# A change to a kernel

A Trainium2 kernel in raw Bass. Each change is traced through the code before it is run; then its result is given, and at the end why.

## The inputs

From the reference program:

~~~python
kernel_name = 'mk_early_fusion_embed_d1_tok_img256_r4_73974f'
~~~

The reference program's inputs, by name, type and shape:

~~~text
x: float32 [64, 64, 64, 3]
x_txt: int32 [64, 77]
L0_tok_fc0_w: float32 [3, 32]
L0_tok_fc0_b: float32 [32]
L0_tok_ln0_g: float32 [32]
L0_tok_ln0_b: float32 [32]
L0_tok_w1r: float32 [4, 32, 32, 12, 12]
L0_tok_w1i: float32 [4, 32, 32, 12, 12]
L0_tok_w2r: float32 [4, 32, 32, 12, 12]
L0_tok_w2i: float32 [4, 32, 32, 12, 12]
L0_tok_conv_w: float32 [4, 32, 32]
L0_tok_conv_b: float32 [4, 32]
L0_tok_ln_g: float32 [4, 32]
L0_tok_ln_b: float32 [4, 32]
L0_tok_fc1_w: float32 [32, 128]
L0_tok_fc1_b: float32 [128]
L0_tok_fc2_w: float32 [128, 64]
L0_tok_fc2_b: float32 [64]
L0_tok_fc3_w: float32 [64, 1]
L0_tok_fc3_b: float32 [1]
L0_txt_token_emb: float32 [8000, 64]
L0_txt_instr_emb: float32 [1024, 64]
L0_txt_arg_emb: float32 [1024, 64]
L0_txt_gamma: float32 [64]
L0_txt_beta: float32 [64]
L0_attn_W_qkv: float32 [192, 64]
L0_attn_W_proj: float32 [64, 64]
L0_attn_b_proj: float32 [64]
L0_attn_temperature: float32 [1]
L0_ffn_route_id: int32 [64]
L0_ffn_Wi: float32 [128, 64]
L0_ffn_bi: float32 [128]
L0_ffn_Wr: float32 [2, 16, 128, 128]
L0_ffn_br: float32 [2, 16, 128]
L0_ffn_Ws: float32 [2, 1, 128, 128]
L0_ffn_bs: float32 [2, 1, 128]
L0_ffn_Wo: float32 [64, 128]
L0_ffn_bo: float32 [64]
~~~

## The kernel

This version passes the check below. Parts that the changes do not touch are left out, as marked.

~~~python
import numpy as np
import concourse.bass as bass
from concourse import mybir
from contextlib import ExitStack, nullcontext
F32 = mybir.dt.float32
I32 = mybir.dt.int32
ALU = mybir.AluOpType
ACT = mybir.ActivationFunctionType
AX = mybir.AxisListType
IMGS, Y, X, C = 64, 64, 64, 32
PAIRS = IMGS // 2
KX, KYH = 12, 12
KY = 2 * KYH
MODES = KYH * KX
LAYERS = 4
CH = C // 2
STEM = 0
COUPLES = PAIRS // 2
TRIG = 2 * KX
EPS = 1e-5
# ... lines 21 to 27 stand in the diff
def at_least(eng, sem, value):
    if isinstance(value, int) and value <= 0:
        return
    eng.wait_ge(sem, value)
def waits_apart(eng, passed):
    eng.sem_inc(passed, 1)
def couple(step, i, per, pairs=2):
    for p in range(pairs):
        for j in range(per):
            step(i, p, j)
def each_step(eng, step, drain, per):
    couple(step, 0, per)
    couple(step, 1, per)
    with eng.Fori(2, COUPLES - 1) as i:
        couple(step, i, per)
    couple(step, COUPLES - 1, per)
    couple(step, COUPLES, per, drain)
def behind(i, p, j, lag, per):
    n, j = divmod(per * p + j - lag, per)
    i, p = i + n // 2, n % 2
    if isinstance(i, int) and not 0 <= i < COUPLES:
        return None
    return i, p, j
def token_network(nc, t, tokens):
    with ExitStack() as ctx:
# ... lines 53 to 57 left out
        g_dram = nc.dram_tensor("g_scratch", [KY, 2, IMGS, 2, 6 * CH * 2], F32).ap()
        wsb = sb("wsb", [128, MODES, 2, C])
# ... lines 60 to 73 left out
        sums, root, inv, step = ([sb(f"{n}{h}", [128, 2, 16]) for h in range(2)] for n in ("sums", "root", "inv", "step"))
# ... lines 75 to 85 left out
        a1 = sb("a1", [128, 4, 512])
        a2 = [sb(f"a2{k}", [128, 2, 512]) for k in range(2)]
        a2h = [a2, [sb(f"a2h{k}", [128, 2, 512]) for k in range(2)]]
        hst = [wsb[:, 16 * p:16 * p + 16].rearrange("p m s c -> p (m s c)") for p in range(2)]
        ident = sb("ident", [128, 128])
        d1 = sb("d1", [128, 2, 2 * KX, 2])
        cy = sb("cy", [128, KY])
        gbx = sb("gbx", [128, LAYERS, 2, C])
# ... lines 94 to 97 left out
        cw = sb("cw", [128, LAYERS, 2 * C])
        cwm = sb("cwm", [128, LAYERS, 2])
        cwl = sb("cwl", [128, 2 * C])
        cb = sb("cb", [64, LAYERS, C])
        cbm = sb("cbm", [64, LAYERS])
# ... lines 103 to 118 left out
        fc3b = sb("fc3b", [128, 1])
        state = sb("state", [128, TXT], I32)
        idx = sb("idx", [128, 3, TH], I32)
        emb = sb("emb", [128, TH, 64])
        txt_gb = sb("txt_gb", [128, 2, 64])
        tstat = sb("tstat", [128, TH])
        tmhalf = sb("tmhalf", [128, TH])
        PAD = 64
# ... lines 127 to 137 stand in the diff
        def main_ps(s, h, u):
            return ps[:, u if is_last(s) else 2 * h + u, :]
        def quad_ps(h):
            return ps[:, h, 0:128]
        t_mid, t_last = ps[:, 4, :], ps[:, 2, :]
        z_mid, z_last = [ps[:, 5 + c, :] for c in range(2)], [ps[:, 6 + c, 0:128] for c in range(2)]
        x_ps = ps[:, 6, 0:2 * MODES]
        a_ps = ps[:, 7, 0:8 * TRIG * 2]
# ... lines 146 to 152 left out
        passed = sem("passed")
# ... lines 154 to 191 left out
        mix_ready = sem("mix_ready")
# ... lines 193 to 205 left out
        idx_ready = sem("idx_ready")
        gathered = sem("gathered")
        tnorm = sem("tnorm")
        trstd_ready = sem("trstd_ready")
        txt_out = sem("txt_out")
        block = ctx.enter_context(nc.Block())
        loads = [(wgram, t["fc0g"]), (pick, t["pick"]), (f0x, t["fc0x"]), (cb, t["conv_b"]), (cw, t["conv_w"]), (gbx, t["gbx"]), (lnp, t["lnp"]), (stem_gb, t["stem_gb"]),
                 (ident, t["ident"]), (d1, t["d1"]), (cy, t["cy"])]
# ... lines 214 to 220 stand in the diff
            return s * PAIRS + g
        def where(i, p, h, lag):
            c = behind(i, p, h, lag, 2)
            return c and (2 * c[0] + c[1], c[2])
        def stored(eng, s, e):
            at_least(eng, g_out[e % ROWBUFS], 32 * (KY // 2 // ROWBUFS * (s - 1) + e // ROWBUFS))
        def by_group(bank):
            return bank.rearrange("i (a s g c) -> i g s a c", s=2, g=2, c=CH)
        def load_rows(eng, b, g, c):
            src = g_dram[:, c, bass.ds(2 * g, 2)].rearrange("k m b n -> k (m b n)")
            eng.dma_start(gin[64 * c:64 * c + KY].rearrange("k m s a c -> k (m s a c)"), src).then_inc(gt_in[b], 16)
            for n in range(2):
                eng.dma_start(gin[64 * c + 32:64 * c + 32 + KY, :, n].rearrange("k m a c -> k m (a c)"),
                              src.rearrange("k (m s n) -> k m s n", m=4, s=2)[:, :, 1 - n]).then_inc(gt_in[b], 16)
        def store_rows(eng, s, e, j):
            for b in range(2):
                eng.wait_ge(gs_ready[b], KY // 2 * (s - 1) + e + 1)
            waits_apart(eng, passed)
# ... lines 239 to 241 left out
        def all_stored(eng, s):
            for n in range(ROWBUFS):
                eng.wait_ge(g_out[n], 32 * (KY // 2 // ROWBUFS) * s)
            waits_apart(eng, passed)
# ... lines 246 to 252 left out
        def _(sp):
            for dst, src in loads:
                sp.dma_start(dst[:], src[:]).then_inc(const_in, 16)
# ... lines 256 to 267 left out
            for dst, src in late_loads:
                sp.dma_start(dst[:], src[:]).then_inc(late_in, 16)
            for dst, name in ((state[:], "state"), (pos, "pos"), (txt_gb[:], "txt_gb")):
                sp.dma_start(dst, t[name]).then_inc(txt_in, 16)
            sp.wait_ge(zeroed, 1)
            def load_w(s, i):
                if not (isinstance(i, int) and i == 0 and isinstance(s, int) and s == 0):
                    sp.wait_ge(w_cent, s * COUPLES + i)
                    waits_apart(sp, passed)
# ... lines 277 to 280 left out
            def store_h(s, g, h):
                sp.wait_ge(hc_ready, 4 * rank(s, g) + 2 * h + 2)
                waits_apart(sp, passed)
# ... lines 284 to 287 left out
            def stem_step(i, p, h):
                g = 2 * i + p
                if behind(i, p, h, 0, 2):
                    if p == 0 and h == 0:
                        load_w(0, i)
                    if h == 1 and (nxt := behind(i, p, 0, -4, 2)):
                        sp.wait_ge(main_ready, 2 * rank(0, g) + 2)
                        waits_apart(sp, passed)
                        load_x(nxt[0], nxt[1])
                if h == 0 and not (isinstance(i, int) and g == 0) and behind(i, p, h, 0, 2) and (nxt := behind(i, p, h, -2, 2)):
                    sp.wait_ge(norm_ready, 4 * g)
                    waits_apart(sp, passed)
# ... lines 300 to 306 left out
            def between(s, final):
                for h in range(2):
                    sp.wait_ge(h_out[h], 16 * PAIRS * s)
                waits_apart(sp, passed)
# ... lines 311 to 318 left out
                waits_apart(sp, passed)
                load_both(1 if final else 0, 1)
            def layer_pass(s):
                between(s, False)
                def step(i, p, h):
                    g = 2 * i + p
                    if p == 0 and h == 0 and behind(i, p, h, 0, 2):
                        load_w(s, i)
                    if nxt := where(i, p, h, -2):
                        sp.wait_ge(main_ready, 2 * rank(s, g) + h + 1)
                        waits_apart(sp, passed)
                        load_h(0, *nxt)
                    if h == 1 and behind(i, p, h, 0, 2) and (nxt := where(i, p, 0, -4)):
                        sp.wait_ge(gt_ready, rank(s, g) + 1 - PAIRS + 1)
                        waits_apart(sp, passed)
                        load_both(0, nxt[0])
                    if h == 0:
                        for lag in (3, 2):
                            if c := where(i, p, h, lag):
                                store_h(s, *c)
                each_step(sp, step, 2, 2)
            def last_pass(s):
                between(s, True)
                def step(i, p, h):
                    g = 2 * i + p
                    if behind(i, p, h, 0, 2) and (nxt := where(i, p, h, -4)):
                        if h == 0:
                            sp.wait_ge(gt_ready, rank(s, g) + 1 - PAIRS + 1)
                            waits_apart(sp, passed)
                            load_both(p, nxt[0])
                        sp.wait_ge(main_ready, 2 * rank(s, g) + h + 1)
                        waits_apart(sp, passed)
                        load_h(p, *nxt)
                    if h == 0 and (c := behind(i, p, 1, 4, 2)):
                        n = 2 * c[0] + c[1]
                        sp.wait_ge(hst_ready, 2 * n + 2)
                        waits_apart(sp, passed)
                        for m in range(2):
                            for k in range(2):
                                for u in range(2):
                                    row = 32 * (2 * k + u)
                                    sp.dma_start(
                                        tokens[bass.ds(2 * n + m, 1)].rearrange("a y x -> (a y) x")[0:Y]
                                        .rearrange("(e k u v) x -> k u v e x", k=2, u=2, v=2)[k, u],
                                        hst[c[1]][row:row + 2].rearrange("v (e m x) -> v m e x", m=2, x=64)[:, m]
                                        ).then_inc(tok_out[c[1]], 16)
                    if isinstance(i, int) and i == COUPLES - 1 and p == 0 and h == 0:
                        sp.wait_ge(tnorm, TNORM)
                        sp.dma_start(tokens[:, Y:Y + TH, :], emb[0:64]).then_inc(txt_out, 16)
                        sp.dma_start(tokens[:, Y + TH:TOK, :], emb[64:128, 0:TXT - TH]).then_inc(txt_out, 16)
                each_step(sp, step, 2, 2)
# ... lines 370 to 373 left out
            for p in range(2):
                sp.wait_ge(tok_out[p], 128 * COUPLES)
        @block.tensor
        def _(pe):
# ... lines 378 to 406 left out
            def conv(s, b, g, h):
                if is_last(s):
                    pe.wait_ge(h_in[b][h], 16 * ((LAYERS - 1) * PAIRS * (1 - b) + (g - b) // 2 + 1) if isinstance(g, int)
# ... lines 410 to 414 left out
                waits_apart(pe, passed)
# ... lines 416 to 424 left out
            def modes(z, b, k, col):
                for c in range(2):
                    for u in range(2):
                        rows = slice(64 * c, 64 * c + 64)
# ... lines 429 to 432 left out
            def i1(s, g, first, end):
                if first == 0:
                    pe.wait_ge(gt_ready, rank(s, g) - PAIRS + 1)
                    pe.wait_ge(x_ready, PAIRS * s if isinstance(g, int) and g < 3 else rank(s, g) - 2)
                    waits_apart(pe, passed)
# ... lines 438 to 441 left out
            def i1_last(b, g, h, e):
                if h == 0 and e == 0:
                    pe.wait_ge(gt_ready, rank(LAYERS, g) - PAIRS + 1)
                if isinstance(g, int):
                    at_least(pe, zl_ready, 8 * g + 4 * h + 2 * e)
                waits_apart(pe, passed)
# ... lines 448 to 536 left out
            def stem():
                def step(i, p, h):
                    if behind(i, p, h, 0, 2):
                        widen_stem(p, i, h)
                    if p == 1 and h == 1 and behind(i, p, h, 0, 2):
                        at_least(pe, x_ready, 2 * i - 1)
                        waits_apart(pe, passed)
                        keep_awake(xs_ps[:, 0, :], 112, 3)
                    if c := where(i, p, h, 3):
                        channels_out(*c)
                    if h == 1 and (c := behind(i, p, h, 2, 2)):
                        f1_x(c[1], 2 * c[0] + c[1])
                    if c := behind(i, p, h, 2, 2):
                        turn_x(c[1], 2 * c[0] + c[1], h)
                    if h == 0 and (c := where(i, p, h, 3)):
                        f2_x(c[0])
                    if h == 1 and (c := where(i, p, h, 4)):
                        modes_out(c[0])
# ... lines 555 to 614 left out
            def mix(s):
                before = KY // 2 * (s - 1)
                pe.wait_ge(x_ready, PAIRS * s)
                pe.wait_ge(w_cent, COUPLES * s)
                pe.wait_ge(hc_ready, 4 * PAIRS * s)
                waits_apart(pe, passed)
                for e in range(KY // 2):
                    if e >= 4:
                        for b in range(2):
                            pe.wait_ge(gs_ready[b], before + e - 3)
                        waits_apart(pe, passed)
# ... lines 626 to 633 left out
                    last.then_inc(mix_ready, 1)
                pe.wait_ge(gs_ready[0], before + KY // 2 - 3)
                waits_apart(pe, passed)
                keep_awake(ps[:, 0, :], 512, 6)
                for b in range(2):
                    pe.wait_ge(gs_ready[b], KY // 2 * s)
                waits_apart(pe, passed)
            def fc1_rows(g, h, k):
                n = 4 * g + 2 * h + k
                pe.wait_ge(hc_ready, 4 * PAIRS * LAYERS + n + 1)
                at_least(pe, a2_ready, n)
                pe.wait_ge(zl_ready, batches_before(g, h, k))
                for y in range(4):
                    rows = slice(32 * y, 32 * y + 32)
# ... lines 648 to 673 left out
            def last_pass(s):
                def step(i, p, h):
                    g = 2 * i + p
                    heads, c, nxt = where(i, p, h, 2), where(i, p, h, 1), where(i, p, h, -2)
                    for k in range(2):
                        if heads:
                            fc1_rows(*heads, k)
                        if k == 0 and behind(i, p, h, 0, 2):
                            widen(s, p, g, h)
                            conv(s, p, g, h)
                        if k == 1 and (d := where(i, p, h, 3)):
                            fc3_rows(*d)
                        if heads:
                            fc2_rows(*heads, k)
                        if nxt:
                            i1_last(1 - p, *nxt, k)
                        if c:
                            turn_last(*c, k)
                each_step(pe, step, 2, 2)
# ... lines 693 to 706 left out
        def _(act):
            act.wait_ge(const_in, NCONST)
            act.wait_ge(consts_ready, CONSTS)
            def square(s, g, h, u):
# ... lines 711 to 713 left out
                if is_last(s):
                    dst = sql[u][:, :, 0:C, :].rearrange("p v c r -> p v (c r)")
                else:
                    dst = sq[u][:, 0:C, :].rearrange("p (v c) n -> p v (c n)", v=2)
# ... lines 718 to 727 left out
            def hc_copy(s, g, h, k):
# ... lines 729 to 731 left out
                dst = ho[h][:, 4 * k:4 * k + 4].rearrange("p a n -> p (a n)")
# ... lines 733 to 735 left out
                else:
                    nc.scalar.copy(dst, t_mid).then_inc(hc_ready, 1)
# ... lines 738 to 740 left out
            def affine(g, h, k):
                act.wait_ge(t_ready, 4 * rank(LAYERS, g) + 2 * h + k + 1)
# ... lines 743 to 752 left out
            def x_copy(s, g):
                act.wait_ge(x_psr, rank(s, g) + 1)
                dst = xsb[:, :, bass.ds(2 * g, 2)]
                if s is STEM:
                    nc.scalar.activation(dst, xs_ps.rearrange("p m k -> p k m"), ACT.Copy, scale=stem_gb[:, 2:3]).then_inc(x_ready, 1)
                else:
                    nc.scalar.copy(dst, x_ps.rearrange("p (m k) -> p k m", m=2)).then_inc(x_ready, 1)
            def coefficients(s, g, n):
                if n == 0:
                    act.wait_ge(gt_in[0], 96 * (rank(s, g) - PAIRS + 1))
                dst, src = gt[0][:, :, :, n, :], gin[:, :, n].rearrange("k m a c -> k c m a")
                if n == 0:
                    nc.scalar.copy(dst, src)
                else:
                    nc.scalar.activation(dst, src, ACT.Copy, scale=side[:]).then_inc(gt_ready, 1)
# ... lines 768 to 781 left out
                def step(i, p, h):
                    g, out = 2 * i + p, where(i, p, h, 3)
                    if out:
                        hc_copy(STEM, *out, 0)
                    if behind(i, p, h, 0, 2):
                        stem_root(g, h)
                    if out:
                        hc_copy(STEM, *out, 1)
                    if h == 1 and (c := where(i, p, h, 2)):
                        ax_copy(c[0])
                    if c := where(i, p, h, 2):
                        hx_copy(*c)
                    if h == 0 and (c := where(i, p, h, 3)):
                        xk_copy(c[0])
                    if h == 1 and (c := where(i, p, h, 4)):
                        x_copy(STEM, c[0])
# ... lines 798 to 840 left out
            def mix(s):
                for e in range(KY // 2):
                    stored(act, s, e)
                    act.wait_ge(mix_ready, KY // 2 * (s - 1) + e + 1)
# ... lines 845 to 858 left out
            def gelu2(g, h, k):
                act.wait_ge(f2_psr, 4 * g + 2 * h + k + 1)
                at_least(act, f3_psr, 2 * g + h - 1)
                nc.scalar.activation(a2h[h][k][:], f2_ps, ACT.Gelu, bias=fc2b[:]).then_inc(a2_ready, 1)
            def last_pass(s):
                def step(i, p, h):
                    heads, c = where(i, p, h, 2), where(i, p, h, 1)
                    for k in range(2):
                        if heads:
                            gelu1(*heads, k)
                        if k == 0 and behind(i, p, h, 0, 2):
                            square(s, 2 * i + p, h, 0)
                            square(s, 2 * i + p, h, 1)
                        if heads:
                            gelu2(*heads, k)
                        if c:
                            affine(*c, k)
                each_step(act, step, 2, 2)
# ... lines 877 to 886 left out
            conv_weights(LAYERS)
            mix(LAYERS)
            for h in range(2):
                act.wait_ge(h_out[h], 16 * PAIRS * LAYERS)
            last_pass(LAYERS)
        @block.vector
        def _(dve):
            def text_rows():
                n = 0
                def link(*ins):
                    nonlocal n
                    for x in ins:
                        x.then_inc(scan, 1)
                    n += len(ins)
                    dve.wait_ge(scan, n)
                v = nc.vector
                link(*[v.memset(tile, 0.0) for tile in (*add, *top)], v.memset(idx[:], 0), v.memset(tmhalf[:], -0.5))
                dve.wait_ge(txt_in, 48)
                link(v.tensor_scalar(add[0][:, PAD + 1:], state[:, 0:TXT - 1], 5.0, None, ALU.is_equal))
                link(v.tensor_tensor(top[0][:, PAD:], add[0][:, PAD:], pos, ALU.mult))
                b = 0
                for d in (1, 2, 4, 8, 16, 32, 64):
                    link(v.tensor_tensor(add[1 - b][:, PAD:], add[b][:, PAD:], add[b][:, PAD - d:PAD - d + TXT], ALU.add),
                         v.tensor_tensor(top[1 - b][:, PAD:], top[b][:, PAD:], top[b][:, PAD - d:PAD - d + TXT], ALU.max))
                    b = 1 - b
                link(v.tensor_tensor(args, pos, top[b][:, PAD:], ALU.subtract))
                for half in range(2):
                    k, r, w = TH * half, slice(64 * half, 64 * half + 64), TH if half == 0 else TXT - TH
                    for m, src in enumerate((state[r, k:k + w], add[b][r, PAD + k:PAD + k + w], args[r, k:k + w])):
                        v.tensor_copy(idx[r, m, 0:w], src).then_inc(idx_ready, 1)
            def chained(n):
                def link(*ins):
                    nonlocal n
                    for x in ins:
                        x.then_inc(tnorm, 1)
# ... lines 922 to 951 stand in the diff
            small = [(cb[:], cbm[:], [64, LAYERS, C]),
                     (cw[:, 0:LAYERS - 1].rearrange("p l (c v) -> p l v c", v=2), cwm[:, 0:LAYERS - 1], [128, LAYERS - 1, 2, C]),
                     (cw[:, LAYERS - 1].rearrange("p (v c) -> p v c", v=2), cwm[:, LAYERS - 1], [128, 2, C]),
                     (wgram[:], wgm[:], [128, 1 + XCH, C]),
                     (f0x[:].rearrange("p w (a c b) -> p (w a) b c", a=2, b=2), f0xm[:], [128, 4, 2, C])]
            for n, (tile, mean, shape) in enumerate(small):
                nc.vector.tensor_reduce(mean, tile, axis=AX.X, op=ALU.add).then_inc(small_step, 1)
                dve.wait_ge(small_step, 2 * n + 1)
                nc.vector.tensor_scalar(mean, mean, 1.0 / C, None, ALU.mult).then_inc(small_step, 1)
                dve.wait_ge(small_step, 2 * n + 2)
                nc.vector.tensor_tensor(tile, tile, mean.unsqueeze(len(shape) - 1).to_broadcast(shape), ALU.subtract
# ... lines 963 to 965 left out
            nc.vector.tensor_tensor(gprod[:], wgram[:, 1:1 + XCH], wgram[:, 0:1].to_broadcast([128, XCH, C]), ALU.mult
                                    ).then_inc(small_step, 1)
            dve.wait_ge(small_step, steps + 1)
            nc.vector.tensor_reduce(gram[:], gprod[:], axis=AX.X, op=ALU.add).then_inc(small_step, 1)
            dve.wait_ge(small_step, steps + 2)
            nc.vector.tensor_tensor(gram[:], gram[:], pick[:, 32:32 + XCH], ALU.add).then_inc(small_step, 1)
            dve.wait_ge(small_step, steps + 3)
            wide = [128, 2, XCH, 16]
            nc.vector.tensor_tensor(quad[:], gram[:].unsqueeze(1).unsqueeze(3).to_broadcast(wide),
                                    pick[:, 0:32].rearrange("p (u n) -> p u n", u=2).unsqueeze(2).to_broadcast(wide), ALU.mult
# ... lines 976 to 979 left out
            for u in range(2):
                nc.vector.memset(sq[u][:, C:C + 1, :], C * EPS).then_inc(consts_ready, 1)
                nc.vector.memset(sql[u][:, :, C:C + 1, :], C * EPS).then_inc(consts_ready, 1)
            nc.vector.tensor_scalar(stem_gb[:, 3:4], stem_gb[:, 3:4], float(Y * X), None, ALU.mult).then_inc(consts_ready, 1)
            for gain in (gbx[:, :, 0, :], lnp[:, 0:1], stem_gb[:, 0:1], stem_gb[:, 2:3]):
                nc.vector.tensor_scalar(gain, gain, float(np.sqrt(C)), None, ALU.mult).then_inc(consts_ready, 1)
            nc.vector.memset(ps[:, 4:8, :], 0.0).then_inc(consts_ready, 1)
            dve.wait_ge(consts_ready, CONSTS - 1)
            nc.vector.tensor_scalar(cb[:], cb[:], float(Y * X), None, ALU.mult).then_inc(consts_ready, 1)
            dve.wait_ge(consts_ready, CONSTS)
            def reduce(s, g, h, u):
# ... lines 991 to 993 left out
                if is_last(s):
                    dst, src = var[u][:].rearrange("p (v r) -> p v r", v=2), sql[u][:].rearrange("p v c r -> p v r c")
                else:
                    dst, src = var[u][:], sq[u][:].rearrange("p c n -> p n c")
                nc.vector.tensor_reduce(dst, src, axis=AX.X, op=ALU.add).then_inc(var_ready, 1)
            def normalise(s, g, h, u):
# ... lines 1000 to 1009 left out
                nc.vector.tensor_tensor(by_px(zt[h][:, u]), by_px(main_ps(s, h, u)), scale, ALU.mult).then_inc(norm_ready, 1)
            def by_input(tile, h):
                return tile.rearrange("p u k v r -> p u (k v) r")[:, :, :, 8 * h:8 * h + 8]
            def quad_form(i, p, h):
                g = 2 * i + p
                q = 2 * g + h
                if h == 0:
                    dve.wait_ge(xp_in[p], 16 * (i + 1))
                dve.wait_ge(main_ready, q + 1)
                nc.vector.tensor_tensor(prod[h][:].rearrange("p u k (v r) -> p u (k v) r", v=2),
                                        quad_ps(h).rearrange("p (u k r) -> p u k r", u=2, r=8), by_input(xp[p], h), ALU.mult
                                        ).then_inc(prod_ready, 1)
                dve.wait_ge(prod_ready, q + 1)
                at_least(dve, root_ready, q - 1)
                nc.vector.tensor_reduce(sums[h][:], prod[h][:].rearrange("p u k n -> p u n k"), axis=AX.X, op=ALU.add
                                        ).then_inc(var_ready, 1)
                dve.wait_ge(var_ready, 2 * q + 1)
                nc.vector.tensor_scalar(sums[h][:], sums[h][:], C * EPS, None, ALU.max).then_inc(var_ready, 1)
            def stem_scale(g, h):
# ... lines 1029 to 1033 left out
                v.tensor_tensor(step[h][:], inv[h][:], inv[h][:], ALU.mult).then_inc(newton, 1)
                dve.wait_ge(newton, 4 * q + 2)
                v.scalar_tensor_tensor(step[h][:], step[h][:], -0.5, sums[h][:], ALU.mult, ALU.mult).then_inc(newton, 1)
                dve.wait_ge(newton, 4 * q + 3)
                v.scalar_tensor_tensor(inv[h][:], step[h][:], 1.5, inv[h][:], ALU.add, ALU.mult).then_inc(newton, 1)
            def stem_normalise(i, p, h):
# ... lines 1040 to 1044 left out
                for u in range(2):
                    part = (slice(None), u, slice(None), slice(None), slice(8 * h, 8 * h + 8))
                    nc.vector.tensor_tensor(hx[p][part], xp[p][part],
                                            inv[h][:, u].rearrange("p (v r) -> p v r", v=2).unsqueeze(1)
                                            .to_broadcast([128, XCH, 2, 8]), ALU.mult).then_inc(norm_ready, 1)
            def channels(s, which):
                return gbx[:, bass.ds(s, 1), which, :].rearrange("p a c -> p (a c)")
            def gain(s, g, h, u):
                z = zt[h][:, u].rearrange("p (c n) -> p c n", c=C)
                dve.wait_ge(norm_ready, 4 * rank(s, g) + 2 * h + u + 1)
                nc.vector.tensor_tensor(z, z, channels(s, 0).unsqueeze(2).to_broadcast([128, C, 16]), ALU.mult
                                        ).then_inc(gain_ready, 1)
            def bias(s, g, h, u):
                z = zt[h][:, u].rearrange("p (c n) -> p c n", c=C)
                dve.wait_ge(gain_ready, 4 * rank(s, g) + 2 * h + u + 1)
                nc.vector.tensor_tensor(z, z, channels(s, 1).unsqueeze(2).to_broadcast([128, C, 16]), ALU.add
# ... lines 1061 to 1071 left out
            def coefficients(b, g):
                dve.wait_ge(gt_in[b], 48 * (g - b) + 96 + 96 * (LAYERS - 1) * PAIRS * (1 - b))
                for n in range(2):
                    dst, src = gt[b][:, :, :, n, :], gin[:, :, n].rearrange("k m a c -> k c m a")
                    if n == 0:
                        nc.vector.tensor_copy(dst, src)
                    else:
                        nc.vector.tensor_scalar(dst, src, side[:], None, ALU.mult).then_inc(gt_ready, 1)
            def w_sum(s, i):
                dve.wait_ge(w_in, 16 * (COUPLES * s + i + 1))
                if not (isinstance(i, int) and i == 0 and s is STEM):
                    dve.wait_ge(w_cent, COUPLES * s + i)
                nc.vector.tensor_reduce(wmean[:], wsb[:, bass.ds(i * WCH, WCH)],
                                        axis=AX.X, op=ALU.add).then_inc(w_mean, 1)
            def stem():
# ... lines 1087 to 1098 stand in the diff
                    couple(step, i, 2)
                text_rows()
                with dve.Fori(2, COUPLES) as i:
                    couple(step, i, 2)
                couple(step, COUPLES, 2, 3)
            def layer(s):
                def even(i, p):
                    here, old = where(i, p, 0, 0), where(i, p, 0, 1)
# ... lines 1107 to 1138 left out
                each_step(dve, lambda i, p, h: odd(i, p) if h else even(i, p), 2, 2)
            def last_pass(s):
                def step(i, p, h):
                    c, nxt = where(i, p, h, 1), where(i, p, h, -2)
                    if c:
                        normalise(s, *c, 0)
                        normalise(s, *c, 1)
                    if behind(i, p, h, 0, 2):
                        reduce(s, 2 * i + p, h, 0)
                    if nxt:
                        z_copy_last(1 - p, *nxt, 0)
                    if behind(i, p, h, 0, 2):
                        reduce(s, 2 * i + p, h, 1)
                    if h == 1 and (soon := where(i, p, 0, -4)):
                        coefficients(p, soon[0])
                    if d := where(i, p, h, 3):
# ... lines 1155 to 1165 stand in the diff
                    at_least(dve, tok_out[b], 64 * (g - b))
                nc.vector.tensor_scalar(hst[b][:, 512 * h:512 * h + 512], f3_ps, fc3b[:], None, ALU.add).then_inc(hst_ready, 1)
            def mix(s):
                for e in range(KY // 2):
                    stored(dve, s, e)
                    dve.wait_ge(mix_ready, KY // 2 * (s - 1) + e + 1)
                    copy = nc.vector.tensor_copy(gs[e % ROWBUFS][:, :, 0], by_group(ps[:, 2 * (e % 4), 0:KX * C]))
                    if e == 0:
                        copy.then_inc(gs_part, 1)
                        dve.wait_ge(gs_part, s)
                        dc = gs[0][0:IMGS, :, 0, 0, 0, :]
                        copy = nc.vector.tensor_tensor(dc, dc, cb[:, bass.ds(s - 1, 1), :]
                                                       .rearrange("p a (g c) -> p (a g) c", g=2), ALU.add)
                    copy.then_inc(gs_ready[0], 1)
            stem()
            dve.wait_ge(x_ready, PAIRS)
            nc.vector.tensor_scalar(xsb[:, 0, :], xsb[:, 0, :], stem_gb[:, 3:4], None, ALU.add).then_inc(dc_ready, 1)
# ... lines 1183 to 1194 stand in the diff
                    z_copy_last(0, 0, h, e)
            coefficients(1, 1)
            last_pass(LAYERS)
        @block.gpsimd
        def _(pool):
            nc.gpsimd.memset(gin[:], 0.0).then_inc(zeroed, 1)
            pool.wait_ge(const_in, NCONST)
            pool.wait_ge(consts_ready, CONSTS)
            def rstds(s, g, h, u):
                pool.wait_ge(var_ready, 4 * rank(s, g) + 2 * h + u + 1)
                nc.gpsimd.tensor_tensor(rstd[u][:], var[u][:], mhalf[:], ALU.pow).then_inc(rstd_ready, 1)
            def w_centre(s, i):
                k = COUPLES * s + i
                chunk = wsb[:, bass.ds(i * WCH, WCH)]
                if s is STEM and isinstance(i, int) and i == 0:
                    pool.wait_ge(late_in, NLATE)
                pool.wait_ge(w_mean, k + 1)
                waits_apart(pool, passed)
                nc.gpsimd.tensor_scalar(wmean[:], wmean[:], 1.0 / C, None, ALU.mult).then_inc(w_sub, 1)
                pool.wait_ge(w_sub, 2 * k + 1)
                nc.gpsimd.tensor_tensor(chunk, chunk, wmean[:].unsqueeze(3).to_broadcast([128, WCH, 2, C]),
                                        ALU.subtract).then_inc(w_sub, 1)
                pool.wait_ge(w_sub, 2 * k + 2)
# ... lines 1218 to 1252 stand in the diff
HEADS, HD = 8, 8
HID, EXPERTS = 128, 16
QPAD = 160
assert 3 * BLK == TOK and KEY0[2] + KEYS == TOK
def attention_and_experts(nc, t, tokens, out):
    with ExitStack() as ctx:
        def sb(name, shape, dt=F32):
# ... lines 1260 to 1367 left out
        def at(i, p, b, lag):
# ... lines 1369 to 1372 left out
        def _(sp):
            for dst, name in loads:
                sp.dma_start(dst[:], t[name]).then_inc(t_const, 16)
# ... lines 1376 to 1382 left out
            for dst, name in expert_loads:
                sp.dma_start(dst[:], t[name]).then_inc(t_experts, 16)
            sp.wait_ge(t_setup, 4)
            def step(i, p, b):
                if b == 0 and at(i, p, 0, 0):
                    if not (isinstance(i, int) and i == 0):
                        sp.wait_ge(h1_ready, num(i, p) - 1)
                        waits_apart(sp, t_passed)
                    load(xr[p], i, p, xr_in[p])
                if b == 0 and at(i, p, 0, 0) and (c := at(i, p, 0, -6)):
                    sp.wait_ge(xn_ready, num(i, p) + 1)
                    waits_apart(sp, t_passed)
                    load(xs[p], c[0], c[1], xs_in[p])
                if b == 0 and (c := at(i, p, 0, 9)):
                    sp.wait_ge(fin_ready, num(c[0], c[1]) + 1)
                    waits_apart(sp, t_passed)
                    for m in range(2):
                        sp.dma_start(out[bass.ds(2 * num(c[0], c[1]) + m, 1)].rearrange("a (b r) d -> (a r) b d", b=3),
                                     fin[c[1]][64 * m:64 * m + BLK]).then_inc(fin_out[c[1]], 16)
            each_step(sp, step, 3, 3)
            for p in range(2):
                sp.wait_ge(fin_out[p], 32 * COUPLES)
        @block.tensor
        def _(pe):
# ... lines 1407 to 1409 left out
            def front1(i, p):
# ... lines 1411 to 1413 left out
                waits_apart(pe, t_passed)
# ... lines 1415 to 1431 left out
            def scores(i, p, b):
# ... lines 1433 to 1437 left out
                waits_apart(pe, t_passed)
                for h in range(2):
                    for m in range(2):
                        rows = slice(64 * h, 64 * h + 64)
# ... lines 1442 to 1466 left out
            def back_o(i, p):
                g = num(i, p)
                pe.wait_ge(osb_ready, g + 1)
                pe.wait_ge(q_ready, min(g + 3, PAIRS) if isinstance(g, int) else g + 3)
                waits_apart(pe, t_passed)
# ... lines 1472 to 1479 left out
            def back_y(i, p):
# ... lines 1481 to 1483 left out
                waits_apart(pe, t_passed)
# ... lines 1485 to 1593 left out
            def step(i, p, b):
                here, prev, old = at(i, p, 0, 0), at(i, p, 0, 3), at(i, p, 0, 6)
                nxt = here and at(i, p, 0, -3)
                if c := at(i, p, b, 1):
                    pT_copy(*c)
                if b == 0 and nxt:
                    xT_copy(*nxt[0:2])
                if b == 0 and old:
                    yT_copy(*old[0:2])
                if b == 1 and prev:
                    oT_copy(*prev[0:2])
                if b == 1 and old:
                    relu_layer(old[0], old[1], 0)
                if here:
                    exp(i, p, b)
                if b == 0 and nxt:
                    qk_copy(*nxt[0:2])
                if b == 0 and old:
                    relu_in(*old[0:2])
                if b == 1 and nxt:
                    v_copy(*nxt[0:2])
                if b == 1 and old:
                    relu_layer(old[0], old[1], 1)
            each_step(act, step, 2, 3)
        @block.vector
        def _(dve):
# ... lines 1620 to 1631 left out
            nc.vector.tensor_scalar(hmask[:], hmask[:], temp[:], None, ALU.mult).then_inc(t_setup, 1)
            def norm(x, n, sq, st, mu, va, chain, base, va_ready, g, free):
                wide = [128, 3, 64]
                nc.vector.tensor_reduce(st[:], x[:], axis=AX.X, op=ALU.add).then_inc(chain, 1)
                dve.wait_ge(chain, base + 4 * g + 1)
                nc.vector.tensor_scalar(mu[:], st[:], 1.0 / 64, None, ALU.mult).then_inc(chain, 1)
                dve.wait_ge(chain, base + 4 * g + 2)
                free()
                nc.vector.tensor_tensor(n[:], x[:], mu[:].unsqueeze(2).to_broadcast(wide), ALU.subtract).then_inc(chain, 1)
                dve.wait_ge(chain, base + 4 * g + 3)
                nc.vector.tensor_tensor(sq[:], n[:], n[:], ALU.mult).then_inc(chain, 1)
                dve.wait_ge(chain, base + 4 * g + 4)
                nc.vector.tensor_reduce(va[:], sq[:], axis=AX.X, op=ALU.add).then_inc(va_ready, 1)
            def norm_end(n, rs, rs_ready, n_ready, g):
                dve.wait_ge(rs_ready, 2 * g + 2)
                nc.vector.tensor_tensor(n[:], n[:], rs[:].unsqueeze(2).to_broadcast([128, 3, 64]), ALU.mult).then_inc(n_ready, 1)
# ... lines 1648 to 1654 left out
            def with_mask(i, p, b):
# ... lines 1656 to 1659 left out
                nc.vector.tensor_tensor(tile[:].rearrange("p (a h) k -> p a h k", a=2),
                                        s_ps.rearrange("p a (h k) -> p a h k", h=4),
                                        mask[:, b, :].unsqueeze(1).unsqueeze(1).to_broadcast([128, 2, 4, KEYS]),
                                        ALU.add).then_inc(sm_ready, 1)
            def row_max(i, p, b):
# ... lines 1665 to 1668 left out
                nc.vector.tensor_reduce(mx[n][:], sm[n][:], axis=AX.X, op=ALU.max).then_inc(mx_ready, 1)
            def o_norm(i, p):
# ... lines 1671 to 1676 left out
                nc.vector.tensor_tensor(osb[:].rearrange("p b (h d) -> p (b h) d", h=HEADS),
                                        sums[:, :, 0:HD], rden[:].unsqueeze(2).to_broadcast([128, 3 * HEADS, HD]),
                                        ALU.mult).then_inc(osb_ready, 1)
# ... lines 1680 to 1697 left out
            def final(i, p):
# ... lines 1699 to 1711 left out
            def step(i, p, b):
                here, prev, old = at(i, p, 0, 0), at(i, p, 0, 3), at(i, p, 0, 6)
                nxt, nxt2 = here and at(i, p, 0, -3), here and at(i, p, 0, -6)
                if here:
                    with_mask(i, p, b)
                if b == 0 and old:
                    norm_end(yn, rs2, rs2_ready, yn_ready, num(old[0], old[1]))
                if b == 0 and nxt:
                    norm1_end(*nxt[0:2])
                if here:
                    row_max(i, p, b)
                if b == 0 and (c := at(i, p, 0, 9)):
                    final(*c[0:2])
                if b == 0 and prev:
                    o_norm(*prev[0:2])
                if b == 1 and prev:
                    weights(*prev[0:2])
                if b == 2 and prev:
                    residual(*prev[0:2])
                if b == 2 and nxt2:
                    norm1(*nxt2[0:2])
            each_step(dve, step, 3, 3)
        @block.gpsimd
        def _(pool):
            pool.wait_ge(t_setup, 6)
            def power(va, rs, va_ready, rs_ready, i, p):
                g = num(i, p)
                pool.wait_ge(va_ready, g + 1)
                waits_apart(pool, t_passed)
                nc.gpsimd.tensor_scalar(va[:], va[:], 1.0 / 64, EPS, ALU.mult, ALU.add).then_inc(rs_ready, 1)
                pool.wait_ge(rs_ready, 2 * g + 1)
                nc.gpsimd.tensor_tensor(rs[:], va[:], mh[:], ALU.pow).then_inc(rs_ready, 1)
            def keys(i, p, m):
# ... lines 1745 to 1748 left out
                wide = [128, HEADS // 2, TOK]
# ... lines 1750 to 1767 left out
            def step(i, p, b):
                here, prev = at(i, p, 0, 0), at(i, p, 0, 3)
                nxt, nxt2 = here and at(i, p, 0, -3), here and at(i, p, 0, -6)
                if here:
                    shift(i, p, b)
                if b < 2 and nxt:
                    keys(nxt[0], nxt[1], b)
                if b == 2 and prev:
                    power(va2, rs2, va2_ready, rs2_ready, *prev[0:2])
                if b == 2 and nxt2:
                    power(va1, rs1, va1_ready, rs1_ready, *nxt2[0:2])
                if b == 2 and prev:
                    with_bias(*prev[0:2])
            each_step(pool, step, 2, 3)
def layouts(inp):
# ... lines 1783 to 1806 left out
    out["conv_w"] = np.concatenate([cw[:, 0:LAYERS - 1], cw[:, LAYERS - 1:].transpose(0, 1, 3, 2).reshape(128, 1, C, 2)],
                                   axis=1).reshape(128, LAYERS, 2 * C)
# ... lines 1809 to 1841 left out
    out["txt_gb"] = np.tile(np.stack([f("L0_txt_gamma"), f("L0_txt_beta")])[None], (128, 1, 1))
    for k in ("token_emb", "instr_emb", "arg_emb"):
        out[k] = f("L0_txt_" + k)
    rows = lambda a: np.concatenate([a, np.zeros((128 - len(a),) + a.shape[1:])])
# ... lines 1846 to 1901 left out
~~~

## The check

Each version is built for the chip and then run in the instruction-level simulator with its race detector on. The run must end, and the outputs must be finite and agree with the reference within bounds. A version can fail by a data race, a semaphore race, a deadlock, NaN or inf, wrong values, a read of memory that it has not written, or a refusal by the build. The simulator fills memory that was never written with NaN and refuses most reads of bytes that still belong to an earlier tile.

## Change 1, to the kernel above

~~~diff
--- before.py
+++ after.py
@@ -21,7 +21,8 @@
 TXT = 77
 TOK = Y + TXT
 TH = (TXT + 1) // 2
-GATHERS = 8
+GATHERS = 3
+TEXT = 3 * ((TXT + 1) // 2) // (4 * GATHERS) + 2
 XCH = 4
 WCH = MODES // COUPLES
 ROWBUFS = 6
@@ -127,11 +128,7 @@
         add = [a1[:, b, 0:PAD + TXT] for b in range(2)]
         top = [a2[0][:, b, 0:PAD + TXT] for b in range(2)]
         pos, args = a1[:, 0, 256:256 + TXT], a2[0][:, 0, 256:256 + TXT]
-        more = a2h[1][0][:].rearrange("p u n -> p (u n)")[:, 0:64 * (TH - 25)].rearrange("p (a n) -> p a n", n=64)
-        by_row = lambda flat: flat.rearrange("p (a n) -> p a n", n=64)
-        a2_rows = [by_row(tile[:].rearrange("p u n -> p (u n)")) for tile in a2]
-        rows1 = [(slice(0, C), by_row(a1[:].rearrange("p y n -> p (y n)"))), (slice(C, TH), a2_rows[0][:, 0:TH - C])]
-        rows2 = [(slice(0, 9), a2_rows[0][:, 7:16]), (slice(9, 25), a2_rows[1]), (slice(25, TH), more)]
+        rows = [emb] + [wsb[:, 32 + 39 * n:32 + 39 * n + TH].rearrange("p m s c -> p m (s c)") for n in range(2)]
         ps = ctx.enter_context(nc.psum_tensor("ps", [128, 8, 512], F32))
         def is_last(s):
             return isinstance(s, int) and s == LAYERS
@@ -214,7 +211,7 @@
         late_loads = [(dyi, t["dyi"]), (ex, t["ex"]), (sgn, t["sgn"]), (side, t["side"]), (fc1, t["fc1_w"]), (fc1b, t["fc1_b"]),
                       (fc2, t["fc2_w"]), (fc2b, t["fc2_b"]), (fc3, t["fc3_w"]), (fc3b, t["fc3_b"])]
         CONSTS = 20
-        TNORM = 16
+        TNORM = 11
         NCONST = 16 * len(loads)
         NLATE = 16 * len(late_loads)
         def rank(s, g):
@@ -922,30 +919,36 @@
                     n += len(ins)
                     dve.wait_ge(tnorm, n)
                 return link
-            def text_sum():
-                v, wide, link = nc.vector, [128, TH, 64], chained(0)
-                dve.wait_ge(gathered, 16 * 3 * TH)
-                for rows in (rows1, rows2):
-                    link(*[v.tensor_tensor(emb[:, piece], emb[:, piece], tile, ALU.add) for piece, tile in rows])
-                link(v.tensor_reduce(tstat[:], emb[:], axis=AX.X, op=ALU.add))
-                link(v.tensor_scalar(tstat[:], tstat[:], 1.0 / 64, None, ALU.mult))
-                link(v.tensor_tensor(emb[:], emb[:], tstat[:].unsqueeze(2).to_broadcast(wide), ALU.subtract))
-            def text_squares():
-                v, link = nc.vector, chained(TNORM - 8)
-                link(*[v.tensor_tensor(tile, emb[:, piece], emb[:, piece], ALU.mult) for piece, tile in rows1])
-                link(*[v.tensor_reduce(tstat[:, piece], tile, axis=AX.X, op=ALU.add) for piece, tile in rows1])
-                link(v.tensor_scalar(tstat[:], tstat[:], 1.0 / 64, EPS, ALU.mult, ALU.add))
-            def text_end(n):
+            def text_part(n):
                 v, wide = nc.vector, [128, TH, 64]
+                per_row = lambda: tstat[:].unsqueeze(2).to_broadcast(wide)
                 if n == 0:
+                    dve.wait_ge(gathered, 16 * 3 * TH)
+                elif n == 9:
                     dve.wait_ge(trstd_ready, 1)
-                    v.tensor_tensor(emb[:], emb[:], tstat[:].unsqueeze(2).to_broadcast(wide), ALU.mult).then_inc(tnorm, 1)
-                if n == 1:
-                    dve.wait_ge(tnorm, TNORM - 2)
-                    v.tensor_tensor(emb[:], emb[:], txt_gb[:, 0:1, :].to_broadcast(wide), ALU.mult).then_inc(tnorm, 1)
+                else:
+                    dve.wait_ge(tnorm, n if n < 9 else n - 1)
+                if n in (0, 1):
+                    last = v.tensor_tensor(emb[:], emb[:], rows[1 + n], ALU.add)
                 if n == 2:
-                    dve.wait_ge(tnorm, TNORM - 1)
-                    v.tensor_tensor(emb[:], emb[:], txt_gb[:, 1:2, :].to_broadcast(wide), ALU.add).then_inc(tnorm, 1)
+                    last = v.tensor_reduce(tstat[:], emb[:], axis=AX.X, op=ALU.add)
+                if n == 3:
+                    last = v.tensor_scalar(tstat[:], tstat[:], 1.0 / 64, None, ALU.mult)
+                if n == 4:
+                    last = v.tensor_tensor(emb[:], emb[:], per_row(), ALU.subtract)
+                if n == 5:
+                    last = v.tensor_tensor(rows[1], emb[:], emb[:], ALU.mult)
+                if n == 6:
+                    last = v.tensor_reduce(tstat[:], rows[1], axis=AX.X, op=ALU.add)
+                if n == 7:
+                    last = v.tensor_scalar(tstat[:], tstat[:], 1.0 / 64, EPS, ALU.mult, ALU.add)
+                if n == 9:
+                    last = v.tensor_tensor(emb[:], emb[:], per_row(), ALU.mult)
+                if n == 10:
+                    last = v.tensor_tensor(emb[:], emb[:], txt_gb[:, 0:1, :].to_broadcast(wide), ALU.mult)
+                if n == 11:
+                    last = v.tensor_tensor(emb[:], emb[:], txt_gb[:, 1:2, :].to_broadcast(wide), ALU.add)
+                last.then_inc(tnorm, 1)
             for p in range(2):
                 nc.vector.memset(xin[p][:], 1.0).then_inc(xin_ones, 1)
             dve.wait_ge(const_in, NCONST)
@@ -1087,12 +1090,12 @@
                 def step(i, p, h):
                     old = behind(i, p, h, 1, 2)
                     here = behind(i, p, h, 0, 2)
+                    if here:
+                        quad_form(i, p, h)
                     if old:
                         o = 2 * old[0] + old[1]
                         stem_scale(o, old[2])
                         stem_normalise(*old)
-                    if here:
-                        quad_form(i, p, h)
                     if p == 0 and h == 1 and here:
                         w_sum(STEM, i)
                 for i in range(2):
@@ -1155,11 +1158,19 @@
                         out_copy(*d, 1 - p if h else p)
                     if nxt:
                         z_copy_last(1 - p, *nxt, 1)
-                    if isinstance(i, int) and i == 1 and p == 0:
-                        text_end(h)
-                    if isinstance(i, int) and i == 1 and p == 1 and h == 0:
-                        text_end(2)
-                each_step(dve, step, 2, 2)
+                    if isinstance(i, int) and TEXT - 2 < i < TEXT + 1:
+                        n = 4 * (i - TEXT + 1) + 2 * p + h
+                        for part in ((0,), (1,), (2, 3), (4,), (5,), (6, 7), (), (9,))[n] if n < 8 else ():
+                            text_part(part)
+                    if isinstance(i, int) and i == TEXT + 1 and p == 0:
+                        text_part(10 + h)
+                for i in range(2):
+                    couple(step, i, 2)
+                with dve.Fori(2, TEXT - 1) as i:
+                    couple(step, i, 2)
+                for i in range(TEXT - 1, COUPLES):
+                    couple(step, i, 2)
+                couple(step, COUPLES, 2, 2)
             def out_copy(g, h, b):
                 dve.wait_ge(f3_psr, 2 * g + h + 1)
                 if h == 0:
@@ -1183,12 +1194,10 @@
             dve.sem_inc(gain_ready, 4 * PAIRS)
             dve.wait_ge(late_in, NLATE)
             mix(1)
-            text_sum()
             with dve.Fori(1, LAYERS) as s:
                 z_copy(s, 0)
                 layer(s)
                 mix(s + 1)
-            text_squares()
             coefficients(0, 0)
             for h in range(2):
                 for e in range(2):
@@ -1218,35 +1227,42 @@
                 waits_apart(pool, passed)
                 nc.gpsimd.tensor_tensor(chunk[:, :, 0, :], chunk[:, :, 0, :], sgn[:].unsqueeze(2).to_broadcast([128, WCH, C]),
                                         ALU.mult).then_inc(w_cent, 1)
-            def run_pass(s, final=False):
+            def run_pass(s):
                 def step(i, p, h):
                     if behind(i, p, h, 0, 2):
                         for u in range(2):
                             rstds(s, 2 * i + p, h, u)
-                        if p == 0 and h == 1 and not final:
+                        if p == 0 and h == 1:
                             w_centre(s, i)
                 each_step(pool, step, 0, 2)
+            def last_pass(s):
+                def step(i, p, h):
+                    if isinstance(i, int):
+                        gather(GATHERS * (4 * i + 2 * p + h))
+                    for u in range(2):
+                        rstds(s, 2 * i + p, h, u)
+                for i in range(TEXT):
+                    couple(step, i, 2)
+                pool.wait_ge(tnorm, TNORM - 3)
+                nc.gpsimd.tensor_tensor(tstat[:], tstat[:], tmhalf[:], ALU.pow).then_inc(trstd_ready, 1)
+                with pool.Fori(TEXT, COUPLES) as i:
+                    couple(step, i, 2)
             def stem():
                 for i in range(COUPLES):
                     w_centre(STEM, i)
-                    if i == 1:
-                        pool.wait_ge(idx_ready, 6)
-                    if i > 0:
-                        gather(GATHERS * (i - 1), min(GATHERS, 3 * TH - GATHERS * (i - 1)))
-            def gather(first, count):
-                for k, c in [divmod(n, TH) for n in range(first, first + count)]:
-                    dst = emb[:, c, :] if k == 0 else [tile[:, c - at.start, :] for at, tile in (rows1, rows2)[k - 1]
-                                                       if at.start <= c < at.stop][0]
+            def gather(first):
+                for k, c in [divmod(n, TH) for n in range(first, min(first + GATHERS, 3 * TH))]:
                     nc.gpsimd.indirect_dma_start(
-                        out=dst, out_offset=None, in_=t[("token_emb", "instr_emb", "arg_emb")[k]],
+                        out=rows[k][:, c, :], out_offset=None, in_=t[("token_emb", "instr_emb", "arg_emb")[k]],
                         in_offset=bass.IndirectOffsetOnAxis(ap=idx[:, k, c:c + 1], axis=0)).then_inc(gathered, 16)
             stem()
             pool.sem_inc(rstd_ready, 4 * PAIRS)
             with pool.Fori(1, LAYERS) as s:
                 run_pass(s)
-            pool.wait_ge(tnorm, TNORM - 3)
-            nc.gpsimd.tensor_tensor(tstat[:], tstat[:], tmhalf[:], ALU.pow).then_inc(trstd_ready, 1)
-            run_pass(LAYERS, final=True)
+            pool.wait_ge(idx_ready, 6)
+            pool.wait_ge(mix_ready, KY // 2 * LAYERS)
+            waits_apart(pool, passed)
+            last_pass(LAYERS)
 BLK = TOK // 3
 KEYS = 119
 KEY0 = [0, 11, 22]
~~~

### Trace

1. Hunks in order.
 - Constants: `GATHERS` 8 to 3, new `TEXT`.
 - `rows` replaces `rows1`/`rows2`: text rows 1 and 2 move from `a1`/`a2`/`a2h` to `wsb`.
 - `TNORM` 16 to 11.
 - `text_sum`, `text_squares`, `text_end` become `text_part(n)`, on `emb`, `tstat`, `rows`, semaphores `gathered`, `tnorm`, `trstd_ready`.
 - Vector `stem`: `quad_form` now precedes `stem_scale`/`stem_normalise` (`sums`, `xp`, `inv`).
 - Vector `last_pass`: the loop is split and text parts are placed in couples near `TEXT`.
 - Main vector stream: the two text calls go.
 - GpSimd: `run_pass` loses `final`; a new `last_pass` holds the gathers, the rstds and the power step; the stem gathers go, and `idx_ready` and `mix_ready` waits come before the last pass.

2. Constants. TXT = 77, so TH = 39. `TEXT = 3 * ((TXT + 1) // 2) // (4 * GATHERS) + 2` = 117 // 12 + 2 = 9 + 2 = 11. COUPLES = 16 and PAIRS = 32.

3. `rows` bounds. `wsb` is [128, 144, 2, 32]. The slices are 32:71 and 71:110, each 39 entries of 64 elements, the shape of `emb`. Both lie inside 144 and are disjoint from each other. `hst` takes `wsb[:, 16 * p:16 * p + 16]`, entries 0 to 31, so the token staging does not touch them.

4. Could the gathers overwrite weights still in use? The last weight reader is `mix(LAYERS)` on TensorE. GpSimd executes `pool.wait_ge(mix_ready, KY // 2 * LAYERS)`, that is 48, and `last.then_inc(mix_ready, 1)` sits on the last matmul of each of 12 trips per mix. The Trainium skill, in "TensorE: Matmul & The Clock Gate", states that matmuls complete in program order, so 48 covers all of them. The last pass runs no `w_centre`. The weight reads are closed off by that wait.

5. Gather coverage. `gather(GATHERS * (4 * i + 2 * p + h))` starts at 0 for (0,0,0), 3 for (0,0,1), 60 for (5,0,0), and 114 for (9,1,0), which covers 114 to 116. Later calls give empty ranges. All 117 are issued, each adding 16, and part 0 waits for `16 * 3 * TH` = 1872, the full total. `idx` was zeroed whole and then copied with six increments of `idx_ready`, matched by `pool.wait_ge(idx_ready, 6)`. No row is missing.

6. `text_part` counts. Parts 0 to 7 raise `tnorm` to 1 through 8; parts 9, 10, 11 raise it to 9, 10, 11. Parts 1 to 7 wait for their own n, part 10 for 9, part 11 for 10, and part 9 for `trstd_ready` 1. The store on SP waits for 11. The dependent vector steps each have a completion wait, and the numbers agree with `TNORM = 11`. GpSimd waits for `TNORM - 3` = 8, which is the increment of part 7.

7. The stem reorder. At q = 2g + h, `quad_form` writes `sums[h]`, last read by `stem_scale` for q-2, one step earlier. It needs `root_ready` q-1, which roots through q-2 supply. For `xp[p]` at pair g, the load needs `norm_ready` 4(g-1), which is pairs through g-2; those were normalised before step (g,0) begins. The moved call therefore does not need `stem_normalise` of q-1. On TensorE, `widen_stem` at q comes before `turn_x` at q-2, so `main_ready` q+1 does not need that normalisation either. The reorder holds in the printed lines.

8. Vector last-pass loop. Static 0 and 1, then `Fori(2, 10)`, static 10 to 15, then the drain at 16. Each couple runs once. The lookahead at i = 15 is cut by `behind`, since i is an int there. Text parts fall at i = 10: n = 0,1,2,3, giving parts 0; 1; 2 and 3; 4. At i = 11: n = 4,5,6,7, giving part 5; parts 6 and 7; nothing; part 9. At i = 12, p = 0: parts 10 and 11. Part 7, the eighth increment, is therefore issued at the end of step (11,0,1).

9. GpSimd last-pass loop. `for i in range(TEXT)` runs couples 0 to 10, each step issuing `rstds` for both u. Then comes `pool.wait_ge(tnorm, TNORM - 3)`, a wait for 8. Only after it does `Fori(TEXT, COUPLES)` produce the rstds of couples 11 to 15. Question: can the vector engine reach part 7 without any rstd of couple 11?

10. Vector step (10,1,1): `where(i, p, h, 1)` gives couple 10, p 1, h 0, and pool has it. Step (11,0,0): 2·0 + 0 - 1 = -1, divmod by 2 is (-1, 1), and i becomes 11 - 1 = 10, p = 1, h = 1. That rstd was issued at pool couple 10. The step then runs `reduce(4, 22, 0, 0)` and `reduce(4, 22, 0, 1)` and part 5. `tnorm` stands at 6.

11. Vector step (11,0,1): `where(11, 0, 1, 1)` gives divmod(0, 2) = (0, 0), so couple 11, p 0, h 0. The first calls are `normalise(s, 22, 0, 0)` and `normalise(s, 22, 0, 1)`. They scale by the rstd of g = 22, h = 0. The waits in `normalise` stand in left-out lines, but GpSimd is the writer, through `tensor_tensor(rstd[u][:], var[u][:], mhalf[:], ALU.pow).then_inc(rstd_ready, 1)`, and the bump `pool.sem_inc(rstd_ready, 4 * PAIRS)` keeps a count of four per pair for its consumer. The count for this half is 4·(4·32 + 22) + 1 = 601; pool stops at 4·150 = 600 after couple 10.

12. The two streams face each other. The vector queue is in order, with `normalise` for 601 ahead of parts 6 and 7, so `tnorm` stays at 6. GpSimd is in order, with the wait for 8 ahead of the rstd that makes 601. No other engine increments either semaphore in the printed code: `tnorm` is raised only by the text parts, and `rstd_ready` only by GpSimd. Putting the power step ahead of `Fori(TEXT, COUPLES)` closes a cycle on every schedule.

13. Slack check. Buffering cannot help, as the missing item is a value not yet computed. An earlier text part would, but parts 6 and 7 belong to index 5 of the tuple, at i = 11, p = 0, h = 1, one step past the last one GpSimd has served.

14. Weighing. The `wsb` reuse, gather totals, `tnorm` counts and stem reorder all close. The one fault found is the wait cycle in couple 11 of the last pass, certain and not timing dependent, subject only to the unprinted wait of `normalise`, whose count the printed increments imply. The forecast is that the run stops with GpSimd at `tnorm` 8 and the vector engine at `rstd_ready` 601.

Verdict before the run: it deadlocks (chance of passing: 5 in 100).

### Result

The version deadlocked.

~~~text
DeadlockException: Deadlock detected!
simulate(): machine quiescent with 14 timeline(s) still parked — deadlock:
  Core 0: DVE waits for PL, PL waits for DVE.
  The program has branches, so an instruction said to be still to come may never run.
  Core 0: DVE is stuck at I-9056 (EventSemaphore, just before kernel.py:1013): rstd_ready (Sem121) is 600 and must be >= 601. PL I-10417 (TensorTensor, kernel.py:1214) would add 1, but comes 4 instructions after I-10402, where PL is stuck; 7 more instructions would add to it.
  Core 0: PL is stuck at I-10402 (TensorTensor, kernel.py:1247): tnorm (Sem174) is 6 and must be >= 8. DVE I-9080 (TensorReduce, kernel.py:942) would add 1, but comes 16 instructions after I-9056, where DVE is stuck; 4 more instructions would add to it.
  Core 0: SP is stuck at I-1052 (EventSemaphore, just before kernel.py:283): main_ready (Sem114) is 301 and must be >= 302. PE I-4538 (Matmult, kernel.py:417) adds 1 on each pass of its loop, and PE is stuck in that loop at I-4667; 7 more instructions would add to it.
  Core 0: PE is stuck at I-4667 (Matmult, kernel.py:402): norm_ready (Sem122) is 600 and must be >= 602. DVE I-9057 (TensorTensor, kernel.py:1013) would add 1, but comes 1 instruction after I-9056, where DVE is stuck; 39 more instructions would add to it.
  Core 0: ACT is
~~~

## Trying a fix

Steps 9 to 12 found this fault. DVE stands at `rstd_ready` 600, needing 601; PL stands at `tnorm` 6, needing 8. A repair must issue couple 11's rstds before PL waits, yet keep the power step ahead of couple 12, since vector part 9 ends couple 11.

~~~diff
--- before.py
+++ after.py
@@ -1242,9 +1242,9 @@
                     for u in range(2):
                         rstds(s, 2 * i + p, h, u)
-                for i in range(TEXT):
+                for i in range(TEXT + 1):
                     couple(step, i, 2)
                 pool.wait_ge(tnorm, TNORM - 3)
                 nc.gpsimd.tensor_tensor(tstat[:], tstat[:], tmhalf[:], ALU.pow).then_inc(trstd_ready, 1)
-                with pool.Fori(TEXT, COUPLES) as i:
+                with pool.Fori(TEXT + 1, COUPLES) as i:
                     couple(step, i, 2)
             def stem():
~~~

GpSimd now serves couples 0 to 11, then takes the power step, then couples 12 to 15. Its last rstds before the wait need only the reduces of vector step (11,1,1), which precede part 9 there, so no cycle remains. The extra static couple adds no gather: its starts, 132 and up, give empty ranges. The remaining risk is a race in the moved text work, unreported before the stop. Chance of passing: 88 in 100.

The patched version passed the check.

The run confirms that the patched order completes and passes with the text work and stem reorder in place; it was not run on a chip. The patch cures the fault. The power step now follows the reduces of vector step (11,1,1), just before part 9. "must issue couple 11's rstds before PL waits" is too strong: with the vector order as it is, only those of (11,0,0) are needed there, and with parts 6 and 7 moved to step (11,0,0) none would be. No hunk was tested alone.

## Why change 1 failed

The deciding rule comes from the code: each queue waits in order, so a wait must not stand ahead of an increment on which its own release depends. Before the change, `text_squares()` ran ahead of the vector `last_pass(LAYERS)`, so GpSimd's wait needed no rstd of that pass. A chip would hang too (not run), since the Trainium skill, in "Debugging Trainium Hangs", names unsatisfiable semaphore waits as a cause.

The trace in hindsight. The forecast was right, and for the real cause. Steps 11 and 12 decided it, with steps 8 and 9 placing part 7 and the GpSimd wait; all four hold.

Step 13 miscounts: the last step that GpSimd has served is (10,1,1), so (11,0,1) is two steps past it. The half that `normalise` needs there, (11,0,0), is one step past.

Step 11 rested on the left-out wait in `normalise`, and the message settles it. Steps 4 and 7 close the `wsb` reuse and the stem reorder partly beside left-out lines; the patched version leaves both as they were and passes. No second fault showed.

To carry over. When side work is interleaved into two engines' pipelined loops, write down the step at which each in-order stream waits and the step at which the other raises that count. Then check that every main-pipeline value which the raising instruction needs first, directly or through another engine, and which the waiting stream itself produces, is produced ahead of the wait.
